# A change to a kernel

A Trainium2 kernel in Tile for eight cores. Each change is traced through the code before it is run; then its result is given, and at the end why.

## The inputs

From the reference program:

~~~python
kernel_name = 'mk_conv_seq_d2_conv_nchw384_70bf76'
~~~

The reference program's inputs, by name, type and shape, before any split over the cores:

~~~text
x: bfloat16 [8, 384, 32, 32]
L0_conv_w_qkv: bfloat16 [1152, 384]
L0_conv_b_qkv: bfloat16 [1152]
L0_conv_w_proj: bfloat16 [384, 384]
L0_conv_b_proj: bfloat16 [384]
L0_conv_g1: bfloat16 [384]
L0_conv_beta1: bfloat16 [384]
L0_conv_g2: bfloat16 [384]
L0_conv_beta2: bfloat16 [384]
L0_conv_w_fc1: bfloat16 [1536, 384]
L0_conv_b_fc1: bfloat16 [1536]
L0_conv_w_fc2: bfloat16 [384, 1536]
L0_conv_b_fc2: bfloat16 [384]
L1_conv_dw_w: bfloat16 [384, 1, 7, 7]
L1_conv_dw_b: bfloat16 [384]
L1_conv_ln_w: bfloat16 [384]
L1_conv_ln_b: bfloat16 [384]
L1_conv_w1: bfloat16 [384, 1536]
L1_conv_b1: bfloat16 [1536]
L1_conv_grn_gamma: bfloat16 [1536]
L1_conv_grn_beta: bfloat16 [1536]
L1_conv_w2: bfloat16 [1536, 384]
L1_conv_b2: bfloat16 [384]
~~~

## The kernel

This version passes the check below.

~~~python
from collections import deque
import concourse.bass as bass
from concourse import mybir
from concourse.libnrt import PhysicalAddress, get_dma_mask_from_physical, logical_to_physical_core_id
from concourse.masks import make_identity
BF = mybir.dt.bfloat16
F32 = mybir.dt.float32
I32 = mybir.dt.int32
ACT = mybir.ActivationFunctionType
OP = mybir.AluOpType
AX = mybir.AxisListType
ENG = mybir.EngineType
C = 384
HID = 1536
NT = 1024
HT = 512
SCALE = 48 ** -0.5
SAFE = 1e25
PW = 38
PR = 40
CHUNKS = ((0, 13), (13, 23), (23, 32))
def input_shard_spec():
    return {"x": (("core_a", "core_b", "hbm"), None, None, None)}
class Filler:
    def __init__(self):
        self.q = deque()
        self.budget = 0.0
        self.last = -100
    def add(self, cost, fn, dl, gap=0):
        self.q.append((cost, fn, dl, gap))
    def _pop(self, now):
        cost, fn, _, _ = self.q.popleft()
        fn()
        self.budget -= cost
        self.last = now
    def force(self, now):
        while any(u[2] <= now for u in self.q):
            self._pop(now)
    def pump(self, now):
        cum, need = 0.0, 0.0
        for cost, _, dl, _ in self.q:
            cum += cost
            need = max(need, cum / max(1, dl - now))
        self.budget = min(self.budget, 0.0) + need
        while self.q and self.budget > 0 and now - self.last >= self.q[0][3]:
            self._pop(now)
    def flush(self):
        while self.q:
            self._pop(0)
def kernel(tc, ins, outs):
    nc = tc.nc
    out = outs[0]
    V, S, G, T, SY = nc.vector, nc.scalar, nc.gpsimd, nc.tensor, nc.sync
    with tc.sbuf_pool(name="const", bufs=1) as cp, tc.sbuf_pool(name="main", bufs=1) as mp, \
            tc.tile_pool(name="dram", bufs=1, space=bass.MemoryType.DRAM) as dp:
        l0bg = tc.sbuf_pool(name="l0b", bufs=1, side="right")
        lb = l0bg.__enter__()
        l0ag = tc.sbuf_pool(name="l0a", bufs=1)
        la = l0ag.__enter__()
        pools = []
        def open_psum(name, **kw):
            g = tc.psum_pool(name=name, bufs=1, reuse_waits="tile")
            pools.append((g, g.__enter__(), kw))
        def close_psum():
            pools.pop()[0].__exit__(None, None, None)
        def mm(dt=F32):
            _, pool, kw = pools[-1]
            return pool.tile([128, 512], dt, name="mm", tag="mm", bufs=kw["mm"])
        open_psum("pa", mm=1)
        pa = pools[-1][1]
        x = mp.tile([128, 3, NT], BF, name="x")
        xin = ins["x"][0].rearrange("(t p) h w -> p t (h w)", p=128)
        stE = cp.tile([128, 128], BF, name="stE")
        V.memset(stE[:], 0.0)
        V.memset(stE[0:4, 48:49], 1.0)
        V.memset(stE[0:4, 112:113], 1.0)
        ones = cp.tile([128, 128], BF, name="ones")
        V.memset(ones[:], 1.0)
        bq = ins["L0_conv_b_qkv"]
        wqkv = la.tile([128, 3, 3 * C], BF, name="wqkv")
        wq_in = ins["L0_conv_w_qkv"]
        for q in range(2):
            SY.dma_start(out=x[:, :, q * 256:(q + 1) * 256], in_=xin[:, :, q * 256:(q + 1) * 256])
        S.dma_start(out=stE[8:11, :], in_=ins["L0_conv_g1"].rearrange("(t p) -> t p", p=128))
        S.dma_start(out=stE[11:14, :], in_=ins["L0_conv_beta1"].rearrange("(t p) -> t p", p=128))
        SY.dma_start_transpose(out=wqkv[:, :, C:2 * C], in_=wq_in[C:2 * C, :])
        SY.dma_start_transpose(out=wqkv[:, :, 0:C], in_=wq_in[0:C, :])
        for (r0, o0) in ((0, C), (4, 0)):
            G.dma_start(out=stE[r0:r0 + 4, :].rearrange("m (e s) -> m e s", s=64)[:, :, 0:48],
                        in_=bq[o0:o0 + C].rearrange("(m e d) -> m e d", e=2, d=48))
        SY.dma_start(out=x[:, :, HT:], in_=xin[:, :, HT:])
        SY.dma_start_transpose(out=wqkv[:, :, 2 * C:3 * C], in_=wq_in[2 * C:3 * C, :])
        S.preload_act_table_set("natural_log_exp_and_others")
        ident = cp.tile([128, 128], BF, name="ident")
        make_identity(nc, ident[:])
        epsc = {}
        for e in (1e-5, 1e-6):
            epsc[e] = cp.tile([128, 1], F32, name=f"eps{len(epsc)}")
            G.memset(epsc[e][:], e)
        wqk = la.tile([128, 3, 8, 2, 64], BF, name="wqk")
        for kt in range(3):
            G.memset(wqk[:, kt, :, :, 48:64], 0.0)
        vt = la.tile([128, 8, 8, 50], BF, name="vt")
        G.memset(vt[:, :, :, 48:50], 1.0)
        identf = cp.tile([128, 128], F32, name="identf")
        V.tensor_copy(out=identf[:], in_=ident[:])
        wproj = lb.tile([128, 3, C], BF, name="wproj")
        wf1 = lb.tile([128, 3, HID], BF, name="wf1")
        wf2 = lb.tile([128, 12, C], BF, name="wf2")
        w1 = cp.tile([128, 3, HID], BF, name="w1")
        w2 = cp.tile([128, 12, C], BF, name="w2")
        SY.dma_start_transpose(out=wproj[:], in_=ins["L0_conv_w_proj"][:, :])
        SY.dma_start_transpose(out=wf1[:], in_=ins["L0_conv_w_fc1"][:, :])
        SY.dma_start_transpose(out=wf2[:], in_=ins["L0_conv_w_fc2"][:, :])
        SY.dma_start(out=w1[:], in_=ins["L1_conv_w1"].rearrange("(t p) d -> p t d", p=128))
        SY.dma_start(out=w2[:], in_=ins["L1_conv_w2"].rearrange("(t p) d -> p t d", p=128))
        wsel = cp.tile([128, 12, 2, 7], BF, name="wsel")
        V.memset(wsel[:], 0.0)
        dw = ins["L1_conv_dw_w"].rearrange("(g c) o kh kw -> c g (o kh) kw", c=32)
        for s in range(4):
            for gy in range(2):
                if s + 4 * gy < 7:
                    SY.dma_start(out=wsel[32 * s:32 * s + 32, :, gy, :], in_=dw[:, :, s + 4 * gy, :])
        names = ["L0_conv_b_proj", "L0_conv_g2", "L0_conv_beta2", "L0_conv_b_fc1", "L0_conv_b_fc2", "L1_conv_dw_b",
                 "L1_conv_ln_w", "L1_conv_ln_b", "L1_conv_b1", "L1_conv_grn_gamma", "L1_conv_grn_beta", "L1_conv_b2"]
        vecin = {n: ins[n] for n in names}
        vecin["b_v"] = bq[2 * C:3 * C]
        names = ["b_v"] + names
        stA = cp.tile([128, 128], BF, name="stA")
        V.memset(stA[:], 0.0)
        col = {}
        r = 0
        for n in names:
            k = vecin[n].shape[0] // 128
            col[n] = r
            r += k
        yp = cp.tile([128, 3, PR, PW], BF, name="yp")
        def late_loads():
            for n in names:
                k = vecin[n].shape[0] // 128
                G.dma_start(out=stA[col[n]:col[n] + k, :], in_=vecin[n].rearrange("(t p) -> t p", p=128))
            G.memset(yp[:], 0.0)
        vecE = cp.tile([128, 32], F32, name="vecE")
        vecs = cp.tile([128, 128], F32, name="vecs")
        def vc(n, i):
            return vecs[:, col[n] + i: col[n] + i + 1]
        mask = cp.tile([128, 32], BF, name="mask")
        wc = cp.tile([128, 12, 14, 32], BF, name="wc")
        gbeta = cp.tile([128, 12], BF, name="gbeta")
        b2p = cp.tile([128, 3], F32, name="b2p")
        def late_vecs():
            tpA = mm(BF)
            T.transpose(tpA[:, 0:128], stA[:], ident[:])
            V.tensor_copy(out=vecs[:], in_=tpA[:, 0:128])
            V.tensor_copy(out=gbeta[:], in_=vecs[:, col["L1_conv_grn_beta"]:col["L1_conv_grn_beta"] + 12])
            G.tensor_tensor(out=mask[:], in0=ident[:, 0:32], in1=ident[:, 32:64], op=OP.add)
            G.tensor_tensor(out=mask[:], in0=mask[:], in1=ident[:, 64:96], op=OP.add)
            G.tensor_tensor(out=mask[:], in0=mask[:], in1=ident[:, 96:128], op=OP.add)
            for g in range(12):
                G.tensor_tensor(out=wc[:, g], in0=mask[:].unsqueeze(1).broadcast_to([128, 14, 32]),
                                in1=wsel[:, g].rearrange("p a b -> p (a b)").unsqueeze(2).broadcast_to([128, 14, 32]),
                                op=OP.mult)
        def emit_b2():
            ps = mm()
            for co in range(3):
                for k in range(12):
                    T.matmul(ps[:, co:co + 1], lhsT=w2[:, k, co * 128:(co + 1) * 128], rhs=gbeta[:, k:k + 1],
                             start=k == 0, stop=k == 11)
            V.tensor_tensor(out=b2p[:], in0=ps[:, 0:3], in1=vecs[:, col["L1_conv_b2"]:col["L1_conv_b2"] + 3], op=OP.add)
        def layernorm(n, src, dst, gcol, bcol, eps, alloc, act_help=False, split=False):
            st = {}
            def sums():
                st["ps"] = ps = alloc()
                for ct in range(3):
                    T.matmul(ps[:, 0:n], lhsT=ones[:], rhs=src(ct), start=ct == 0, stop=ct == 2)
                if not split:
                    cen()
            def cen():
                ps = st["ps"]
                st["xc"] = xc = mp.tile([128, 3, HT], BF, name="xc", tag="ln_xc", bufs=2)
                sq = mp.tile([128, 3, HT], BF, name="sq", tag="ln_sq", bufs=2)
                st["sq"] = sq
                for ct in range(3):
                    V.scalar_tensor_tensor(out=xc[:, ct, 0:n], in0=ps[:, 0:n], scalar=-1.0 / C, in1=src(ct), op0=OP.mult,
                                           op1=OP.add)
                    if act_help:
                        S.activation(out=sq[:, ct, 0:n], in_=xc[:, ct, 0:n], func=ACT.Square)
                    else:
                        V.tensor_tensor(out=sq[:, ct, 0:n], in0=xc[:, ct, 0:n], in1=xc[:, ct, 0:n], op=OP.mult)
            def sqs():
                st["ps2"] = ps2 = alloc()
                for ct in range(3):
                    T.matmul(ps2[:, 0:n], lhsT=ones[:], rhs=st["sq"][:, ct, 0:n], start=ct == 0, stop=ct == 2)
            def fin():
                xc, ps2 = st["xc"], st["ps2"]
                lnv = mp.tile([128, HT], F32, name="lnv", tag="ln_v", bufs=2)
                rs = mp.tile([128, HT], BF, name="rs", tag="ln_r", bufs=2)
                S.activation(out=lnv[:, 0:n], in_=ps2[:, 0:n], func=ACT.Ln, bias=epsc[eps][:], scale=1.0 / C)
                S.activation(out=rs[:, 0:n], in_=lnv[:, 0:n], func=ACT.Exp, scale=-0.5)
                for ct in range(3):
                    V.tensor_tensor(out=xc[:, ct, 0:n], in0=xc[:, ct, 0:n], in1=rs[:, 0:n], op=OP.mult)
                    if act_help and ct == 1:
                        S.activation(out=dst(ct), in_=xc[:, ct, 0:n], func=ACT.Identity, scale=gcol(ct), bias=bcol(ct))
                    else:
                        V.tensor_scalar(out=dst(ct), in0=xc[:, ct, 0:n], scalar1=gcol(ct), scalar2=bcol(ct), op0=OP.mult,
                                        op1=OP.add)
            return (sums, cen, sqs, fin) if split else (sums, sqs, fin)
        xn = mp.tile([128, 3, NT], BF, name="xn")
        qk = la.tile([128, 8, NT], BF, name="qk")
        h = lb.tile([128, 12, HT], BF, name="h")
        ot = lb.tile([128, 3, NT], BF, name="ot")
        otok = la.tile([128, 4, C], BF, name="otok")
        db = mp.tile([128, 2, 2, 4, 2, 4], F32, name="db")
        sl = [slice(0, HT), slice(HT, NT)]
        ordered = tc.manual_schedule(engines={ENG.PE, ENG.Activation, ENG.Pool})
        ordered.__enter__()
        wt = mm()
        def warm(n):
            for _ in range(n):
                T.matmul(wt[:].rearrange("p (a b) -> p a b", b=128), lhsT=ones[:],
                         rhs=ones[:].unsqueeze(1).broadcast_to([128, 4, 128]), start=True, stop=True)
        def al0():
            return pa.tile([128, 2, HT], F32, name="s", tag="s", bufs=3)[:, 0]
        def alo():
            return pa.tile([128, 512], F32, name="o", tag="o", bufs=1)
        def ln1(t, n, alloc, help_, split=False):
            return layernorm(n, lambda ct: x[:, ct, t:t + n], lambda ct: xn[:, ct, t:t + n],
                             lambda ct: vecE[:, 8 + ct:9 + ct], lambda ct: vecE[:, 11 + ct:12 + ct], 1e-5, alloc, help_, split)
        def wqk_copy(m, eng):
            o0 = 96 * m
            for kt in range(3):
                eng(out=wqk[:, kt, m, :, 0:48], in_=wqkv[:, kt, o0:o0 + 96].rearrange("p (e d) -> p e d", d=48))
        la1, lb1, lc1 = ln1(0, 256, al0, True), ln1(256, 256, al0, True), ln1(HT, HT, alo, False, True)
        warm(5)
        la1[0]()
        lb1[0]()
        warm(2)
        la1[1]()
        lb1[1]()
        tpE = pa.tile([128, 2, HT], BF, name="s", tag="s", bufs=3)
        T.transpose(tpE[:, 0, 0:128], stE[:], ident[:])
        V.tensor_copy(out=vecE[:], in_=tpE[:, 0, 0:32])
        dve_order = tc.manual_schedule(engines={ENG.DVE})
        lc1[0]()
        dve_order.__enter__()
        la1[2]()
        lb1[2]()
        for m in (4, 0, 5, 1, 6, 2, 7, 3):
            wqk_copy(m, G.tensor_copy)
        late_loads()
        warm(5)
        def qk_part(m, t, n, alloc=mm):
            ps = alloc()
            for kt in range(3):
                T.matmul(ps[:, 0:n], lhsT=wqk[:, kt, m].rearrange("p e d -> p (e d)"), rhs=xn[:, kt, t:t + n], start=kt == 0,
                         stop=kt == 2)
            bcol = (m - 4) if m >= 4 else 4 + m
            V.tensor_scalar(out=qk[:, m, t:t + n], in0=ps[:, 0:n], scalar1=vecE[:, bcol:bcol + 1], scalar2=None, op0=OP.add)
        def qk_unit(m, f):
            qk_part(m, f * HT, HT)
        def v_unit(t):
            ps = mm()
            for kt in range(3):
                T.matmul(ps[:, 0:C], lhsT=xn[:, kt, t * 128:(t + 1) * 128], rhs=wqkv[:, kt, 2 * C:3 * C],
                         start=kt == 0, stop=kt == 2)
            V.tensor_copy(out=vt[:, t, :, 0:48], in_=ps[:, 0:C].rearrange("p (h d) -> p h d", h=8))
        qk_part(4, 0, 256, al0)
        warm(3)
        qk_part(4, 256, 256, al0)
        warm(2)
        qk_unit(0, 0)
        lc1[1]()
        dve_order.__exit__(None, None, None)
        def fallback(qb):
            with tc.For_i(0, 4, hint_engines=()) as p:
                kc = la.tile([128, NT], BF, name="kc", tag="kc", bufs=1)
                qc = la.tile([128, HT], BF, name="qc", tag="qc", bufs=1)
                vcur = la.tile([128, 8, 2, 50], BF, name="vcur", tag="vcur", bufs=1)
                V.tensor_copy(out=kc[:], in_=qk[:, bass.ds(p + 4, 1), :].rearrange("p o n -> p (o n)"))
                V.tensor_copy(out=qc[:], in_=qk[:, bass.ds(p, 1), sl[qb]].rearrange("p o n -> p (o n)"))
                V.tensor_copy(out=vcur[:], in_=vt[:, :, bass.ds(p * 2, 2), :])
                rm = la.tile([128, 8], F32, name="rm", tag="rm", bufs=1)
                for e in range(2):
                    hp = slice(64 * e, 64 * e + 48)
                    for t in range(4):
                        two = la.tile([128, 2], F32, name="two", tag="two", bufs=2)
                        for kh in range(2):
                            ps = mm()
                            T.matmul(ps[:], lhsT=qc[hp, t * 128:(t + 1) * 128], rhs=kc[hp, sl[kh]], start=True, stop=True)
                            V.tensor_reduce(out=two[:, kh:kh + 1], in_=ps[:], axis=AX.X, op=OP.max)
                        V.tensor_reduce(out=rm[:, e * 4 + t:e * 4 + t + 1], in_=two[:], axis=AX.X, op=OP.max, negate=True)
                ps = mm()
                T.transpose(ps[0:8, 0:128], rm[:], identf[:])
                rmT = la.tile([8, 128], BF, name="rmT", tag="rmT", bufs=1)
                V.tensor_copy(out=rmT[:], in_=ps[0:8, 0:128])
                for e in range(2):
                    SY.dma_start(out=qc[64 * e + 48:64 * e + 49, :].rearrange("o (t q) -> o t q", t=4),
                                 in_=rmT[4 * e:4 * e + 4, :])
                for e in range(2):
                    hp = slice(64 * e, 64 * e + 49)
                    Pf = la.tile([128, 8, HT], BF, name="Pf", tag="Pf", bufs=1)
                    for kt in range(8):
                        ps = mm()
                        T.matmul(ps[:], lhsT=kc[hp, kt * 128:(kt + 1) * 128], rhs=qc[hp, :], start=True, stop=True)
                        S.activation(out=Pf[:, kt], in_=ps[:], func=ACT.Exp, scale=SCALE)
                    o = mm()
                    ov = o[:].rearrange("p (q d) -> p q d", d=128)
                    for q in range(4):
                        for kt in range(8):
                            T.matmul(ov[:, q, 0:49], lhsT=Pf[:, kt, q * 128:(q + 1) * 128],
                                     rhs=vcur[:, kt, e, 0:49],
                                     start=kt == 0, stop=kt == 7)
                    rf = la.tile([128, 4, 1], F32, name="rf", tag="rf", bufs=2)
                    V.reciprocal(out=rf[:], in_=ov[:, :, 48:49])
                    V.tensor_tensor(out=otok[:, :, bass.ds(p * 96 + e * 48, 48)], in0=ov[:, :, 0:48],
                                    in1=rf[:].broadcast_to([128, 4, 48]), op=OP.mult)
        def av_groups(qb, p, P):
            o = pa.tile([128, 2, 4, 64], F32, name="o", tag="o", bufs=1)
            for e in range(2):
                for q in range(4):
                    for kt in range(8):
                        T.matmul(o[:, e, q, 0:49], lhsT=P[:, kt, e, q * 128:(q + 1) * 128],
                                 rhs=vt[:, kt, 2 * p + e, 0:49], start=kt == 0, stop=kt == 7)
                    if e == 0 or q < 3:
                        yield
            V.tensor_copy(out=db[:, qb, 0, p], in_=o[:, :, :, 48])
            V.reciprocal(out=db[:, qb, 1, p], in_=db[:, qb, 0, p])
            for e in range(2):
                V.tensor_tensor(out=otok[:, :, p * 96 + e * 48:p * 96 + e * 48 + 48], in0=o[:, e, :, 0:48],
                                in1=db[:, qb, 1, p, e].unsqueeze(2).broadcast_to([128, 4, 48]), op=OP.mult)
        def flag_max(qb):
            dm = mp.tile([128, 1], F32, name=f"dm{qb}")
            V.tensor_reduce(out=dm[:], in_=db[:, qb].rearrange("p k a e q -> p (k a e q)"), axis=AX.X, op=OP.max)
            return dm
        def flag_calc(qb, dm):
            nT = mm()
            T.transpose(nT[0:1, 0:128], dm[:], identf[:])
            nm2 = mp.tile([1, 1], F32, name=f"nm{qb}")
            V.tensor_reduce(out=nm2[:], in_=nT[0:1, 0:128], axis=AX.X, op=OP.max)
            flag = mp.tile([1, 1], I32, name=f"flag{qb}")
            V.tensor_scalar(out=flag[:], in0=nm2[:], scalar1=SAFE, scalar2=None, op0=OP.is_gt)
            return flag
        def guard(qb, flag):
            fv = nc.values_load(flag[0:1, 0:1], engines=[ENG.PE, ENG.Activation, ENG.DVE, ENG.SP, ENG.Pool], min_val=0, max_val=1,
                                skip_runtime_bounds_check_because="a comparison result")
            with tc.If(fv != 0):
                fallback(qb)
        def o_transpose(qb, ct):
            tp = mm(BF)
            for q in range(4):
                T.transpose(tp[:, q * 128:(q + 1) * 128], otok[:, q, ct * 128:(ct + 1) * 128], ident[:])
            V.tensor_scalar(out=ot[:, ct, sl[qb]], in0=tp[:], scalar1=vc("b_v", ct), scalar2=None, op0=OP.add)
        def proj(f, co):
            ps = mm()
            for kt in range(3):
                T.matmul(ps[:], lhsT=wproj[:, kt, co * 128:(co + 1) * 128], rhs=ot[:, kt, sl[f]], start=kt == 0, stop=kt == 2)
            V.scalar_tensor_tensor(out=x[:, co, sl[f]], in0=ps[:], scalar=vc("L0_conv_b_proj", co), in1=x[:, co, sl[f]],
                                   op0=OP.add, op1=OP.add)
        def fc1(f, m, alloc):
            ps = alloc()
            for kt in range(3):
                T.matmul(ps[:], lhsT=wf1[:, kt, m * 128:(m + 1) * 128], rhs=xn[:, kt, sl[f]], start=kt == 0, stop=kt == 2)
            return ps
        def fc1_pre(m, alloc=mm):
            ps = fc1(0, m, alloc)
            V.tensor_scalar(out=h[:, m], in0=ps[:], scalar1=vc("L0_conv_b_fc1", m), scalar2=None, op0=OP.add)
        def fc2(f, co):
            ps = mm()
            for k in range(12):
                T.matmul(ps[:], lhsT=wf2[:, k, co * 128:(co + 1) * 128], rhs=h[:, k], start=k == 0, stop=k == 11)
            V.scalar_tensor_tensor(out=yp[:, co, 3 + 16 * f:19 + 16 * f, 3:35],
                                   in0=ps[:].rearrange("p (r w) -> p r w", w=32), scalar=vc("L0_conv_b_fc2", co),
                                   in1=x[:, co, sl[f]].rearrange("p (r w) -> p r w", w=32), op0=OP.add, op1=OP.add)
        def ln2(f, alloc):
            return layernorm(HT, lambda ct: x[:, ct, sl[f]], lambda ct: xn[:, ct, sl[f]],
                             lambda ct: vc("L0_conv_g2", ct), lambda ct: vc("L0_conv_beta2", ct), 1e-5, alloc)
        fl = Filler()
        fl.add(0.8, lambda: qk_unit(5, 0), 3)
        fl.add(0.8, lambda: qk_unit(1, 0), 4)
        fl.add(0.8, lc1[2], 4)
        fl.add(0.0, lc1[3], 4)
        for t in range(4):
            fl.add(0.6, lambda t=t: v_unit(t), 8, 1)
        fl.add(0.8, lambda: qk_unit(4, 1), 8)
        fl.add(0.8, lambda: qk_unit(5, 1), 12)
        for t in range(4, 8):
            fl.add(0.6, lambda t=t: v_unit(t), 12)
        for p in range(2, 4):
            fl.add(0.8, lambda p=p: qk_unit(4 + p, 0), 8 * p)
            fl.add(0.8, lambda p=p: qk_unit(p, 0), 8 * p)
            fl.add(0.8, lambda p=p: qk_unit(4 + p, 1), 8 * p + 4)
        fl.add(0.3, late_vecs, 26)
        for p in range(4):
            fl.add(0.8, lambda p=p: qk_unit(p, 1), 32 + 2 * p)
        slots = [(s, kt) for k0 in (0, 4) for s in (0, 1) for kt in range(k0, k0 + 4)]
        slots += [(s, kt) for s in range(2, 8) for kt in range(8)]
        avs = {12 + i: (0, 2) for i in range(4)}
        for s in range(1, 7):
            for i in range(1, 8):
                avs[8 * (s + 1) + i] = (s, 2 if i == 4 else 1)
        for i in range(1, 8):
            avs[32 + i] = (3, 2 if i < 5 else 0)
        Ps, avg = {}, {}
        for now2 in range(0, 64, 2):
            sts = []
            fl.force(now2 + 1)
            for now in (now2, now2 + 1):
                st, kt = slots[now]
                qb, p = st // 4, st % 4
                if st not in Ps:
                    Ps[st] = la.tile([128, 8, 2, HT], BF, name="P", tag="P", bufs=2)
                    avg[st] = av_groups(qb, p, Ps[st])
                s = pa.tile([128, 2, HT], F32, name="s", tag="s", bufs=3)
                sts.append(s)
                for e in range(2):
                    T.matmul(s[:, e], lhsT=qk[64 * e:64 * e + 48, 4 + p, kt * 128:(kt + 1) * 128],
                             rhs=qk[64 * e:64 * e + 48, p, sl[qb]], start=True, stop=True)
            for now, s in zip((now2, now2 + 1), sts):
                S.activation(out=Ps[slots[now][0]][:, slots[now][1]], in_=s[:], func=ACT.Exp, scale=SCALE)
            fl.pump(now2)
            for now in (now2, now2 + 1):
                if now in avs:
                    for _ in range(avs[now][1]):
                        next(avg[avs[now][0]], None)
            fl.pump(now2 + 1)
            now = now2
            if now == 36:
                dm = flag_max(0)
            if now == 38:
                flag0 = flag_calc(0, dm)
            if now == 42:
                guard(0, flag0)
                for ct in range(3):
                    fl.add(0.3, lambda ct=ct: o_transpose(0, ct), 44)
                for co in range(3):
                    fl.add(0.8, lambda co=co: proj(0, co), 47, 1 if co == 0 else 0)
                a, b, c = ln2(0, mm)
                fl.add(0.8, a, 49, 1)
                fl.add(0.8, b, 52, 3)
                fl.add(0.0, c, 53, 1)
                for m in range(6):
                    fl.add(0.8, lambda m=m: fc1_pre(m), 64, 3 if m == 0 else 0)
        fl.flush()
        def fc1_gelu(f, m, alloc):
            ps = fc1(f, m, alloc)
            S.activation(out=h[:, m], in_=ps[:], func=ACT.Gelu, bias=vc("L0_conv_b_fc1", m))
        fc1_pre(6, mm)
        for _ in avg[7]:
            pass
        dm = flag_max(1)
        close_psum()
        open_psum("pb", mm=8)
        fc1_pre(7, mm)
        fc1_pre(8, mm)
        flag1 = flag_calc(1, dm)
        for m in range(9, 12):
            fc1_pre(m, mm)
        guard(1, flag1)
        S.preload_act_table_set("gelu_and_others")
        for i in range(4):
            S.activation(out=h[:, 3 * i:3 * i + 3], in_=h[:, 3 * i:3 * i + 3], func=ACT.Gelu)
        S.preload_act_table_set("natural_log_exp_and_others")
        for ct in range(3):
            o_transpose(1, ct)
        for co in range(3):
            proj(1, co)
        a, b, c = ln2(1, mm)
        a()
        fc2(0, 0)
        b()
        c()
        S.preload_act_table_set("gelu_and_others")
        fc2(0, 1)
        fc2(0, 2)
        D = dp.tile([C, PR * PW], BF, name="ypd")
        Dw = D[:].rearrange("(t p) n -> p t n", p=128)
        Dr = D[:].rearrange("(g c) n -> c g n", c=32)
        def ypd_write(co, r0, r1):
            SY.dma_start(out=Dw[:, co, r0 * PW:r1 * PW], in_=yp[:, co, r0:r1].rearrange("p r w -> p (r w)"))
        l0ag.__exit__(None, None, None)
        l1ag = tc.sbuf_pool(name="l1a", bufs=1)
        qa = l1ag.__enter__()
        ccA = qa.tile([128, 12, 17 * PW], BF, name="ccA")
        ccB = qa.tile([128, 12, 23 * PW], BF, name="ccB")
        G.memset(ccA[96:128, :, 16 * PW:17 * PW], 0.0)
        for co in range(3):
            ypd_write(co, 0, 19)
        for s in range(4):
            nr = 17 if s < 3 else 16
            SY.dma_start(out=ccA[32 * s:32 * s + 32, :, 0:nr * PW], in_=Dr[:, :, s * PW:(s + nr) * PW])
        for m in range(12):
            fc1_gelu(1, m, mm)
        for co in range(3):
            fc2(1, co)
            ypd_write(co, 19, PR)
        for (c0, c1) in ((13, 27), (27, 36)):
            for s in range(4):
                SY.dma_start(out=ccB[32 * s:32 * s + 32, :, (c0 - 13) * PW:(c1 - 13) * PW],
                             in_=Dr[:, :, (c0 + s) * PW:(c1 + s) * PW])
        z = qa.tile([128, 3, NT], BF, name="z")
        y1 = qa.tile([128, 12, NT], BF, name="y1")
        gss = mp.tile([128, 12, 3], F32, name="gss")
        def conv(ci, ct):
            r0, r1 = CHUNKS[ci]
            n = (r1 - r0) * 32
            src, base = (ccA, 0) if ci == 0 else (ccB, 13)
            ps = mm()
            for gi in range(14):
                gy, dx = gi // 7, gi % 7
                for j in range(4):
                    sv = src[:, ct * 4 + j, :].rearrange("p (r w) -> p r w", w=PW)
                    a0 = r0 - base + 4 * gy
                    T.matmul(ps[32 * j:32 * j + 32, 0:n], lhsT=wc[:, ct * 4 + j, gi, :],
                             rhs=sv[:, a0:a0 + r1 - r0, dx:dx + 32],
                             start=gi == 0, stop=gi == 13, tile_position=(0, 32 * j))
            V.tensor_scalar(out=z[:, ct, r0 * 32:r1 * 32], in0=ps[:, 0:n], scalar1=vc("L1_conv_dw_b", ct), scalar2=None, op0=OP.add)
        def ln3(ci):
            r0, r1 = CHUNKS[ci]
            t = slice(r0 * 32, r1 * 32)
            return layernorm((r1 - r0) * 32, lambda ct: z[:, ct, t], lambda ct: xn[:, ct, t],
                             lambda ct: vc("L1_conv_ln_w", ct), lambda ct: vc("L1_conv_ln_b", ct), 1e-6, mm)
        def w1_mm(ci, m):
            r0, r1 = CHUNKS[ci]
            n = (r1 - r0) * 32
            ps = mm()
            for kt in range(3):
                T.matmul(ps[:, 0:n], lhsT=w1[:, kt, m * 128:(m + 1) * 128], rhs=xn[:, kt, r0 * 32:r1 * 32], start=kt == 0, stop=kt == 2)
            return ps
        def w1_act(ci, m, ps):
            r0, r1 = CHUNKS[ci]
            n = (r1 - r0) * 32
            S.activation(out=y1[:, m, r0 * 32:r1 * 32], in_=ps[:, 0:n], func=ACT.Gelu, bias=vc("L1_conv_b1", m))
            junk = mp.tile([128, HT], BF, name="junk", tag="junk", bufs=3)
            ys, acc = y1[:, m, r0 * 32:r1 * 32], gss[:, m, ci:ci + 1]
            if ci < 2 and m % 3 == 1:
                jp = mp.tile([128, HT], BF, name="junkp", tag="junkp", bufs=2)
                G.tensor_tensor(out=jp[:, 0:n], in0=ys, in1=ys, op=OP.mult)
                V.tensor_scalar(out=junk[:, 0:n], in0=jp[:, 0:n], scalar1=1.0, scalar2=0.0, op0=OP.mult, op1=OP.add, accum_out=acc)
            else:
                V.scalar_tensor_tensor(out=junk[:, 0:n], in0=ys, scalar=1.0, in1=ys, op0=OP.mult, op1=OP.mult, accum_out=acc)
        lnA, lnB, lnC = ln3(0), ln3(1), ln3(2)
        for ct in range(3):
            conv(0, ct)
        S.preload_act_table_set("natural_log_exp_and_others")
        conv(1, 0)
        lnA[0]()
        conv(1, 1)
        lnA[1]()
        lnA[2]()
        conv(1, 2)
        conv(2, 0)
        lnB[0]()
        conv(2, 1)
        lnB[1]()
        lnB[2]()
        conv(2, 2)
        pend = [(m, w1_mm(0, m)) for m in range(2)]
        lnC[0]()
        pend += [(m, w1_mm(0, m)) for m in range(2, 5)]
        lnC[1]()
        lnC[2]()
        S.preload_act_table_set("gelu_and_others")
        for (m, ps) in pend:
            w1_act(0, m, ps)
        for m in range(5, 12):
            w1_act(0, m, w1_mm(0, m))
        for ci in (1, 2):
            for m in range(12):
                w1_act(ci, m, w1_mm(ci, m))
        emit_b2()
        gs = mp.tile([128, 12], F32, name="gs")
        V.tensor_reduce(out=gs[:], in_=gss[:], axis=AX.X, op=OP.add)
        gx = mp.tile([128, 12], F32, name="gx")
        gsum = mp.tile([128, 1], F32, name="gsum")
        S.preload_act_table_set("sqrt_and_others")
        S.activation(out=gx[:], in_=gs[:], func=ACT.Sqrt, accum_out=gsum[:])
        onesf = cp.tile([128, 128], F32, name="onesf")
        G.memset(onesf[:], 1.0 / HID)
        ps = mm()
        T.matmul(ps[:, 0:1], lhsT=onesf[:], rhs=gsum[:], start=True, stop=True)
        gd = mp.tile([128, 1], F32, name="gd")
        V.tensor_scalar(out=gd[:], in0=ps[:, 0:1], scalar1=1e-6, scalar2=None, op0=OP.add)
        V.reciprocal(out=gd[:], in_=gd[:])
        gsc = mp.tile([128, 12], F32, name="gsc")
        V.scalar_tensor_tensor(out=gsc[:], in0=gx[:], scalar=gd[:], in1=vecs[:, col["L1_conv_grn_gamma"]:col["L1_conv_grn_gamma"] + 12],
                               op0=OP.mult, op1=OP.mult)
        V.tensor_scalar(out=gsc[:], in0=gsc[:], scalar1=1.0, scalar2=None, op0=OP.add)
        for k in range(12):
            if k % 3 == 2:
                S.mul(out=w2[:, k], in_=w2[:, k], mul=gsc[:, k:k + 1])
            else:
                V.tensor_scalar(out=w2[:, k], in0=w2[:, k], scalar1=gsc[:, k:k + 1], scalar2=None, op0=OP.mult)
        ordered.__exit__(None, None, None)
        l0bg.__exit__(None, None, None)
        l1bg = tc.sbuf_pool(name="l1b", bufs=1, side="right")
        qp = l1bg.__enter__()
        recv = qp.tile([128, 6, 7, HT], BF, name="recv")
        ob = qp.tile([128, 6, HT], BF, name="ob")
        def chip_pa(arm, rank):
            node = arm.pa.node_id
            lg = arm.logical - arm.logical % 8 + rank
            return PhysicalAddress.from_phys(logical_to_physical_core_id(lg, node, trn_type="TRN2"), node)
        pieces = [(0, 0, 256), (0, 256, 256)] + [(i, 0, HT) for i in range(1, 6)]
        with tc.collective(replica_groups=[list(range(8))], shared_outs=[recv[:]], sems=len(pieces)) as cl:
            for pi, (i, off, n) in enumerate(pieces):
                hf, co = i // 3, i % 3
                t0 = hf * HT + off
                r0, nr = t0 // 32, n // 32
                ps = mm()
                for k in range(12):
                    T.matmul(ps[:, 0:n], lhsT=w2[:, k, co * 128:(co + 1) * 128], rhs=y1[:, k, t0:t0 + n], start=k == 0, stop=k == 11)
                V.scalar_tensor_tensor(out=ob[:, i, off:off + n].rearrange("p (r w) -> p r w", w=32),
                                       in0=ps[:, 0:n].rearrange("p (r w) -> p r w", w=32), scalar=b2p[:, co:co + 1],
                                       in1=yp[:, co, 3 + r0:3 + r0 + nr, 3:35], op0=OP.add, op1=OP.add)
                ov = out[:, co * 128:(co + 1) * 128, r0:r0 + nr, :].rearrange("b p h w -> p b (h w)")
                for arm in tc.SwitchCoreId([ENG.Pool, ENG.SP]):
                    rk = arm.logical % 8
                    pa0 = chip_pa(arm, 0)
                    if rk:
                        cl.remote_dma(recv[:, i, rk - 1, off:off + n], ob[:, i, off:off + n], remote_sem=cl.sems[pi], pid=pa0.pnc,
                                      routing_id=pa0.rid, dma_engine_mask=get_dma_mask_from_physical(arm.pa.phys, pa0.phys))
                    else:
                        if pi == 0:
                            cl.wait_entry_barrier(synchronizes=[recv[:]])
                        tot = 0
                        for q in range(1, 8):
                            tot += bin(get_dma_mask_from_physical(chip_pa(arm, q).phys, pa0.phys)).count("1")
                        SY.dma_start(out=ov[:, 0:1], in_=ob[:, i:i + 1, off:off + n])
                        cl.wait_inc(cl.sems[pi], tot, acquire=[recv[:, i, :, off:off + n]])
                        SY.dma_start(out=ov[:, 1:8], in_=recv[:, i, :, off:off + n])
        l1bg.__exit__(None, None, None)
        l1ag.__exit__(None, None, None)
        close_psum()
~~~

## The check

Each version is built for the chip and then run in the instruction-level simulator with its race detector on. The run must end, and the outputs must be finite and agree with the reference within bounds. A version can fail by a data race, a semaphore race, a deadlock, NaN or inf, wrong values, a read of memory that it has not written, or a refusal by the build. The simulator fills memory that was never written with NaN and refuses most reads of bytes that still belong to an earlier tile. Tile gives a tile its slot at its first write; tiles of one tag take their slots in the order in which the code first writes them, while other ready work may be reordered; a deadlock over slots is found when the kernel is built.

## Change 1, to the kernel above

~~~diff
--- before.py
+++ after.py
@@ -36,13 +36,14 @@
     def force(self, now):
         while any(u[2] <= now for u in self.q):
             self._pop(now)
-    def pump(self, now):
+    def pump(self, now, most):
         cum, need = 0.0, 0.0
         for cost, _, dl, _ in self.q:
             cum += cost
             need = max(need, cum / max(1, dl - now))
         self.budget = min(self.budget, 0.0) + need
-        while self.q and self.budget > 0 and now - self.last >= self.q[0][3]:
+        while self.q and self.budget > 0 and most > 0 and now - self.last >= self.q[0][3]:
+            most -= self.q[0][0] > 0
             self._pop(now)
     def flush(self):
         while self.q:
@@ -191,12 +192,15 @@
                 st["ps2"] = ps2 = alloc()
                 for ct in range(3):
                     T.matmul(ps2[:, 0:n], lhsT=ones[:], rhs=st["sq"][:, ct, 0:n], start=ct == 0, stop=ct == 2)
-            def fin():
-                xc, ps2 = st["xc"], st["ps2"]
-                lnv = mp.tile([128, HT], F32, name="lnv", tag="ln_v", bufs=2)
+            def rstd():
+                ps2 = st["ps2"]
+                lnv = mp.tile([128, HT], F32, name="lnv", tag="ln_v", bufs=1)
                 rs = mp.tile([128, HT], BF, name="rs", tag="ln_r", bufs=2)
                 S.activation(out=lnv[:, 0:n], in_=ps2[:, 0:n], func=ACT.Ln, bias=epsc[eps][:], scale=1.0 / C)
                 S.activation(out=rs[:, 0:n], in_=lnv[:, 0:n], func=ACT.Exp, scale=-0.5)
+                st["rs"] = rs
+            def apply():
+                xc, rs = st["xc"], st["rs"]
                 for ct in range(3):
                     V.tensor_tensor(out=xc[:, ct, 0:n], in0=xc[:, ct, 0:n], in1=rs[:, 0:n], op=OP.mult)
                     if act_help and ct == 1:
@@ -204,7 +208,10 @@
                     else:
                         V.tensor_scalar(out=dst(ct), in0=xc[:, ct, 0:n], scalar1=gcol(ct), scalar2=bcol(ct), op0=OP.mult,
                                         op1=OP.add)
-            return (sums, cen, sqs, fin) if split else (sums, sqs, fin)
+            def fin():
+                rstd()
+                apply()
+            return (sums, cen, sqs, fin, rstd, apply) if split else (sums, sqs, fin)
         xn = mp.tile([128, 3, NT], BF, name="xn")
         qk = la.tile([128, 8, NT], BF, name="qk")
         h = lb.tile([128, 12, HT], BF, name="h")
@@ -230,25 +237,29 @@
             o0 = 96 * m
             for kt in range(3):
                 eng(out=wqk[:, kt, m, :, 0:48], in_=wqkv[:, kt, o0:o0 + 96].rearrange("p (e d) -> p e d", d=48))
-        la1, lb1, lc1 = ln1(0, 256, al0, True), ln1(256, 256, al0, True), ln1(HT, HT, alo, False, True)
+        la1, lb1, lc1 = ln1(0, 256, al0, True, True), ln1(256, 256, al0, True, True), ln1(HT, HT, alo, False, True)
         warm(5)
         la1[0]()
+        la1[1]()
         lb1[0]()
+        lb1[1]()
         warm(2)
-        la1[1]()
-        lb1[1]()
+        la1[2]()
+        lb1[2]()
         tpE = pa.tile([128, 2, HT], BF, name="s", tag="s", bufs=3)
         T.transpose(tpE[:, 0, 0:128], stE[:], ident[:])
+        la1[4]()
         V.tensor_copy(out=vecE[:], in_=tpE[:, 0, 0:32])
+        lb1[4]()
         dve_order = tc.manual_schedule(engines={ENG.DVE})
         lc1[0]()
         dve_order.__enter__()
-        la1[2]()
-        lb1[2]()
+        la1[5]()
+        lb1[5]()
         for m in (4, 0, 5, 1, 6, 2, 7, 3):
             wqk_copy(m, G.tensor_copy)
         late_loads()
-        warm(5)
+        warm(6)
         def qk_part(m, t, n, alloc=mm):
             ps = alloc()
             for kt in range(3):
@@ -259,15 +270,13 @@
         def qk_unit(m, f):
             qk_part(m, f * HT, HT)
         def v_unit(t):
-            ps = mm()
+            ps = alo()
             for kt in range(3):
                 T.matmul(ps[:, 0:C], lhsT=xn[:, kt, t * 128:(t + 1) * 128], rhs=wqkv[:, kt, 2 * C:3 * C],
                          start=kt == 0, stop=kt == 2)
             V.tensor_copy(out=vt[:, t, :, 0:48], in_=ps[:, 0:C].rearrange("p (h d) -> p h d", h=8))
         qk_part(4, 0, 256, al0)
-        warm(3)
         qk_part(4, 256, 256, al0)
-        warm(2)
         qk_unit(0, 0)
         lc1[1]()
         dve_order.__exit__(None, None, None)
@@ -298,18 +307,19 @@
                                  in_=rmT[4 * e:4 * e + 4, :])
                 for e in range(2):
                     hp = slice(64 * e, 64 * e + 49)
-                    Pf = la.tile([128, 8, HT], BF, name="Pf", tag="Pf", bufs=1)
-                    for kt in range(8):
-                        ps = mm()
-                        T.matmul(ps[:], lhsT=kc[hp, kt * 128:(kt + 1) * 128], rhs=qc[hp, :], start=True, stop=True)
-                        S.activation(out=Pf[:, kt], in_=ps[:], func=ACT.Exp, scale=SCALE)
                     o = mm()
                     ov = o[:].rearrange("p (q d) -> p q d", d=128)
-                    for q in range(4):
+                    for qh in range(2):
+                        Pf = la.tile([128, 8, 256], BF, name="Pf", tag="Pf", bufs=1)
                         for kt in range(8):
-                            T.matmul(ov[:, q, 0:49], lhsT=Pf[:, kt, q * 128:(q + 1) * 128],
-                                     rhs=vcur[:, kt, e, 0:49],
-                                     start=kt == 0, stop=kt == 7)
+                            ps = mm()
+                            T.matmul(ps[:, 0:256], lhsT=kc[hp, kt * 128:(kt + 1) * 128], rhs=qc[hp, qh * 256:(qh + 1) * 256],
+                                     start=True, stop=True)
+                            S.activation(out=Pf[:, kt], in_=ps[:, 0:256], func=ACT.Exp, scale=SCALE)
+                        for q in range(2):
+                            for kt in range(8):
+                                T.matmul(ov[:, 2 * qh + q, 0:49], lhsT=Pf[:, kt, q * 128:(q + 1) * 128],
+                                         rhs=vcur[:, kt, e, 0:49], start=kt == 0, stop=kt == 7)
                     rf = la.tile([128, 4, 1], F32, name="rf", tag="rf", bufs=2)
                     V.reciprocal(out=rf[:], in_=ov[:, :, 48:49])
                     V.tensor_tensor(out=otok[:, :, bass.ds(p * 96 + e * 48, 48)], in0=ov[:, :, 0:48],
@@ -379,51 +389,51 @@
         fl.add(0.8, lambda: qk_unit(1, 0), 4)
         fl.add(0.8, lc1[2], 4)
         fl.add(0.0, lc1[3], 4)
-        for t in range(4):
-            fl.add(0.6, lambda t=t: v_unit(t), 8, 1)
+        fl.add(0.6, lambda: v_unit(0), 6, 1)
+        fl.add(0.6, lambda: v_unit(1), 6)
         fl.add(0.8, lambda: qk_unit(4, 1), 8)
+        fl.add(0.6, lambda: v_unit(2), 10)
         fl.add(0.8, lambda: qk_unit(5, 1), 12)
-        for t in range(4, 8):
-            fl.add(0.6, lambda t=t: v_unit(t), 12)
-        for p in range(2, 4):
-            fl.add(0.8, lambda p=p: qk_unit(4 + p, 0), 8 * p)
-            fl.add(0.8, lambda p=p: qk_unit(p, 0), 8 * p)
-            fl.add(0.8, lambda p=p: qk_unit(4 + p, 1), 8 * p + 4)
-        fl.add(0.3, late_vecs, 26)
+        fl.add(0.6, lambda: v_unit(3), 14)
+        fl.add(0.6, lambda: v_unit(4), 14)
+        fl.add(0.8, lambda: qk_unit(6, 0), 16)
+        fl.add(0.6, lambda: v_unit(5), 16)
+        fl.add(0.8, lambda: qk_unit(2, 0), 16)
+        fl.add(0.6, lambda: v_unit(6), 18)
+        fl.add(0.6, lambda: v_unit(7), 18)
+        fl.add(0.8, lambda: qk_unit(6, 1), 20)
+        fl.add(0.8, lambda: qk_unit(7, 0), 24)
+        fl.add(0.8, lambda: qk_unit(3, 0), 24)
+        fl.add(0.3, late_vecs, 28)
+        fl.add(0.8, lambda: qk_unit(7, 1), 28)
         for p in range(4):
-            fl.add(0.8, lambda p=p: qk_unit(p, 1), 32 + 2 * p)
+            fl.add(0.8, lambda p=p: qk_unit(p, 1), 32 + 3 * p)
         slots = [(s, kt) for k0 in (0, 4) for s in (0, 1) for kt in range(k0, k0 + 4)]
         slots += [(s, kt) for s in range(2, 8) for kt in range(8)]
-        avs = {12 + i: (0, 2) for i in range(4)}
-        for s in range(1, 7):
-            for i in range(1, 8):
-                avs[8 * (s + 1) + i] = (s, 2 if i == 4 else 1)
-        for i in range(1, 8):
-            avs[32 + i] = (3, 2 if i < 5 else 0)
+        av_at = [a + i // 2 for a in (18, 23, 28, 33) for i in range(8)] + [a + i for a in (41, 50) for i in range(8)]
+        av_at += [59 + i // 2 for i in range(8)]
+        avs = {}
+        for i, at in enumerate(av_at):
+            avs.setdefault(at, []).append(i // 8)
         Ps, avg = {}, {}
-        for now2 in range(0, 64, 2):
+        for now in range(0, 64, 2):
             sts = []
-            fl.force(now2 + 1)
-            for now in (now2, now2 + 1):
-                st, kt = slots[now]
+            fl.force(now + 1)
+            for st, kt in slots[now:now + 2]:
                 qb, p = st // 4, st % 4
                 if st not in Ps:
-                    Ps[st] = la.tile([128, 8, 2, HT], BF, name="P", tag="P", bufs=2)
+                    Ps[st] = la.tile([128, 8, 2, HT], BF, name="P", tag="P", bufs=3)
                     avg[st] = av_groups(qb, p, Ps[st])
                 s = pa.tile([128, 2, HT], F32, name="s", tag="s", bufs=3)
                 sts.append(s)
                 for e in range(2):
                     T.matmul(s[:, e], lhsT=qk[64 * e:64 * e + 48, 4 + p, kt * 128:(kt + 1) * 128],
                              rhs=qk[64 * e:64 * e + 48, p, sl[qb]], start=True, stop=True)
-            for now, s in zip((now2, now2 + 1), sts):
-                S.activation(out=Ps[slots[now][0]][:, slots[now][1]], in_=s[:], func=ACT.Exp, scale=SCALE)
-            fl.pump(now2)
-            for now in (now2, now2 + 1):
-                if now in avs:
-                    for _ in range(avs[now][1]):
-                        next(avg[avs[now][0]], None)
-            fl.pump(now2 + 1)
-            now = now2
+            for (st, kt), s in zip(slots[now:now + 2], sts):
+                S.activation(out=Ps[st][:, kt], in_=s[:], func=ACT.Exp, scale=SCALE)
+            fl.pump(now + 1, 2 if now < 18 else 1)
+            for a in avs.get(now, []) + avs.get(now + 1, []):
+                next(avg[a], None)
             if now == 36:
                 dm = flag_max(0)
             if now == 38:
@@ -431,29 +441,27 @@
             if now == 42:
                 guard(0, flag0)
                 for ct in range(3):
-                    fl.add(0.3, lambda ct=ct: o_transpose(0, ct), 44)
+                    fl.add(0.3, lambda ct=ct: o_transpose(0, ct), 48 + ct)
                 for co in range(3):
-                    fl.add(0.8, lambda co=co: proj(0, co), 47, 1 if co == 0 else 0)
+                    fl.add(0.8, lambda co=co: proj(0, co), 54)
                 a, b, c = ln2(0, mm)
-                fl.add(0.8, a, 49, 1)
-                fl.add(0.8, b, 52, 3)
-                fl.add(0.0, c, 53, 1)
-                for m in range(6):
-                    fl.add(0.8, lambda m=m: fc1_pre(m), 64, 3 if m == 0 else 0)
+                fl.add(0.8, a, 56, 1)
+                fl.add(0.8, b, 60, 3)
+                fl.add(0.0, c, 62, 1)
         fl.flush()
         def fc1_gelu(f, m, alloc):
             ps = fc1(f, m, alloc)
             S.activation(out=h[:, m], in_=ps[:], func=ACT.Gelu, bias=vc("L0_conv_b_fc1", m))
-        fc1_pre(6, mm)
+        fc1_pre(0, mm)
         for _ in avg[7]:
             pass
         dm = flag_max(1)
         close_psum()
         open_psum("pb", mm=8)
-        fc1_pre(7, mm)
-        fc1_pre(8, mm)
+        for m in range(1, 6):
+            fc1_pre(m, mm)
         flag1 = flag_calc(1, dm)
-        for m in range(9, 12):
+        for m in range(6, 12):
             fc1_pre(m, mm)
         guard(1, flag1)
         S.preload_act_table_set("gelu_and_others")
@@ -530,7 +538,7 @@
             r0, r1 = CHUNKS[ci]
             n = (r1 - r0) * 32
             S.activation(out=y1[:, m, r0 * 32:r1 * 32], in_=ps[:, 0:n], func=ACT.Gelu, bias=vc("L1_conv_b1", m))
-            junk = mp.tile([128, HT], BF, name="junk", tag="junk", bufs=3)
+            junk = mp.tile([128, HT], BF, name="junk", tag="junk", bufs=2)
             ys, acc = y1[:, m, r0 * 32:r1 * 32], gss[:, m, ci:ci + 1]
             if ci < 2 and m % 3 == 1:
                 jp = mp.tile([128, HT], BF, name="junkp", tag="junkp", bufs=2)
~~~

### Trace

1. Hunks in order.
- `pump` takes `most`, a cap on costed pops.
- `fin` is split into `rstd` and `apply`; tag `ln_v` goes from 2 to 1 buffer.
- The opening order of `la1`/`lb1` changes, and so do the warm counts.
- `v_unit` moves from tag `mm` to tag `o` (1 bank).
- `fallback`: `Pf` becomes `[128, 8, 256]`, `o = mm()` moves up, and a `qh` loop wraps the scores and the AV matmuls.
- New filler deadlines, new `av_at`, tag `P` goes from 2 to 3 buffers.
- Later deadlines for `o_transpose`, `proj` and `ln2`; `fc1_pre` is moved later; `junk` goes from 3 to 2.

2. `pump`. The single remaining call is `fl.pump(now + 1, 2 if now < 18 else 1)`, so the signature matches. `force` still pops from the front while any deadline is due, so a tighter cap delays a unit only to its deadline.

3. Opening order. Tag `s` has 3 buffers. First writes: la1 sums (slot 0), lb1 sums (1), la1 squares (2), lb1 squares (0 again), `tpE` (1 again). Slot 0 is last read by `la1[1]()`, slot 1 by `lb1[1]()`, both issued earlier. The next tiles, from `qk_part(4, 0, 256, al0)`, follow `la1[4]` and the `vecE` copy. Does `apply` read `vecE` too early? `la1[5]()` comes after `V.tensor_copy(out=vecE[:]...`, which closes that. With one `ln_v`, lb1's Ln waits for la1's Exp, which is earlier on Activation. `ln_r` and `ln_xc` have two slots; lc1's use comes after both applies. `wt` is last written by `warm(6)`, and the next `mm` tile is in `qk_unit(0, 0)`, with no warm after it.

4. `v_unit` on tag `o`. Could a `v_unit` fall between the first and last write of an `av_groups` tile and block PE? Group 0 starts at 18. In iteration 18, `fl.force(19)` pops every unit with deadline 18 that is still queued, so `v_unit(6)` and `v_unit(7)` are out before the avs loop. The lc1 tiles on `o` come earlier in the queue, and `lc1[3]` precedes `v_unit(0)`. This also puts all eight `vt` writes before the first AV read.

5. Query and key deadlines. Slot 0 is stage 0; stage 1 begins at 4 (units due 3 and 4); key halves are needed at 8 and 12 (due 8 and 12). Stage 2 starts at 16 with m=6 and m=2 due 16, second half due 20. Stage 3 starts at 24, due 24 and 28. Stages 4 to 7 at 32, 40, 48, 56 need units due 32, 35, 38, 41. All precede their reads.

6. AV schedule. `av_groups` has 7 yields, so the eighth `next` runs the last group and the evacuation; `av_at` gives eight per stage. Stage 0 runs over 18..21, stage 1 over 23..26, stage 2 over 28..31, stage 3 over 33..36, stage 4 over 41..48, stage 5 over 50..57, stage 6 over 59..62. Groups on tag `o` never overlap. P slots: stage 3 (24) reuses stage 0 (done 21), stage 4 (32) stage 1 (26), stage 5 (40) stage 2 (31), stage 6 (48) stage 3 (36), stage 7 (56) stage 4 (48). `flag_max(0)` at 36 comes after stage 3's evacuation in the same iteration.

7. `otok` is shared by both query halves. Does stage 4's evacuation in iteration 48 overwrite columns 0:96 before `o_transpose(0, 0)` reads them? That unit is due 48, and `force(49)` pops it before the avs. ct 1 is due 49 and is popped with it. ct 2 (columns 256:384) is due 50, before stage 6 writes 192:288 at 62. Closed.

8. SBUF, bytes per partition, with 32-byte rounding.
- `cp`: 41536.
- `mp`: x, xn, ln_xc, ln_sq 4 × 6144 = 24576; ln_v 2048; ln_r 2048; db 512; junk 2048; junkp 2048; small tiles 608. Total 33888.
- `lb`: 2304 + 9216 + 9216 + 12288 + 6144 = 39168.
- `la`: wqkv 6912, wqk 6144, vt 6400, qk 16384, otok 3072, P 49152, kc 2048, qc 1024, vcur 1600, Pf 4096, small 416. Total 97248.
- Sum 211840. The Trainium skill's SBUF page gives about 208 KiB usable, so about 1,000 bytes remain. It fits, narrowly. The later `l1a` pool needs 67200 in place of 97248.

9. `fallback` and tag `mm`. The first guard is issued at `if now == 42: guard(0, flag0)`, while the open pool is `open_psum("pa", mm=1)`; the pool's 8 banks are 3 × 2 for `s`, 1 for `o`, 1 for `mm`. So `mm()` has exactly one slot there. Trace for e = 0:
- `o = mm()` makes the tile; it takes no slot until its first write.
- qh = 0: eight `ps = mm()` tiles are written by PE and read by `S.activation(out=Pf[:, kt]...)`, each freed before the next.
- qh = 0, q = 0, kt = 0: `T.matmul(ov[:, 2 * qh + q, 0:49]...` is the first write of `o`. It takes the single slot. Columns for q = 0, 1 are filled.
- qh = 1, kt = 0: `ps = mm()`, then `T.matmul(ps[:, 0:256]...` needs a slot of tag `mm`. The only one is held by `o`.
- `o` is released after its last accessor: `V.reciprocal(out=rf[:], in_=ov[:, :, 48:49])` and the two-operand multiply after it. Those read `ov` for q = 2, 3, written by PE matmuls that read the second `Pf`, which the Exp fills from the blocked `ps`.

10. Does any reordering break this cycle? The chain is ps(qh=1) → release of `o` → reciprocal → ov matmuls q = 2, 3 → Pf → ps(qh=1). Every link is a data dependency or the slot, so no schedule helps; PE is also in `tc.manual_schedule`. Taking the slot at the `tile()` call would only block sooner, at qh = 0. In the old code all `Pf` scores preceded the first write of `o`, and no `mm` tile came in between. That the branch is seldom taken does not help, because its body is scheduled at build.

11. The rest. `guard(1, flag1)` runs under `mm=8`, where `o` and `ps` coexist. In the tail, `fc1_pre(0..11)` writes all of `h` before the Gelu loop, and `fl.flush()` puts `ln2`'s last part ahead of `fc1_pre(0, mm)`. `junk` with two buffers has DVE as its only writer and no later reader.

12. Weighing. The schedule, the shared `o` tag and the `otok` deadlines close, and space fits with about 1,000 bytes left, a minor doubt. The certain fault is the slot cycle on tag `mm` inside `fallback(0)`, in every schedule, met when the kernel is built. The forecast is a deadlock.

Verdict before the run: it deadlocks (chance of passing: 4 in 100).

### Result

The version deadlocked.

~~~text
concourse.bass_interp.DeadlockException: Deadlock detected!
Tile mm_1089 (needed by I-1090, InstMatmult from kernel.py::316) is waiting for a slot of tag 'mm' (without tag= or offset=, a tile's tag is its name) of pool 'pa' (bufs=1); all of that tag's slots are held by mm_1046.
If the tiles on a line above must be live at the same time, raise bufs= for their tag or give some of them another tag.
Core 0, ins I-1091, InstActivation from kernel.py::318 deadlocked waiting for instruction I-1090, InstMatmult from kernel.py::316 to complete in instruction I-1091
Core 0, ins I-1093, InstMatmult from kernel.py::316 deadlocked waiting for instruction I-1090, InstMatmult from kernel.py::316 to start in instruction I-1093
Core 0, ins I-1094, InstActivation from kernel.py::318 deadlocked waiting for instruction I-1093, InstMatmult from kernel.py::316 to complete in instruction I-1094
Core 0, ins I-1094, InstActivation from kernel.py::318 deadlocked waiting for instruction I-1091, InstActivation from kernel.py::318 to start in instruction I-1094
Core 0, ins I-1096, InstMatmult from kernel.py::316 deadlocked waiting for instruction I-1093, InstMatmult from kernel.py::316 to start in instruction I-1096
Core 0, ins I-1097, InstActivation from kernel.py::318 deadlocked waiting for instruction I-1094, InstActivation from kernel.py::318 to start in instruction I-1097
Core 0, ins I-1099, InstMatmult from kernel.py::316 deadlocked waiting for instruction I-109
~~~

## Trying a fix

Step 9 found this fault. The waiting tile mm_1089, needed by I-1090 at line 316, is its second-half score tile `ps`; the holder mm_1046 is `o`, in pool 'pa' with bufs=1. Evacuating each half before the next half's scores removes the overlap.

~~~diff
--- before.py
+++ after.py
@@ -308,6 +308,4 @@
                 for e in range(2):
                     hp = slice(64 * e, 64 * e + 49)
-                    o = mm()
-                    ov = o[:].rearrange("p (q d) -> p q d", d=128)
                     for qh in range(2):
                         Pf = la.tile([128, 8, 256], BF, name="Pf", tag="Pf", bufs=1)
@@ -317,12 +315,14 @@
                                      start=True, stop=True)
                             S.activation(out=Pf[:, kt], in_=ps[:, 0:256], func=ACT.Exp, scale=SCALE)
+                        o = mm()
+                        ov = o[:, 0:256].rearrange("p (q d) -> p q d", d=128)
                         for q in range(2):
                             for kt in range(8):
-                                T.matmul(ov[:, 2 * qh + q, 0:49], lhsT=Pf[:, kt, q * 128:(q + 1) * 128],
+                                T.matmul(ov[:, q, 0:49], lhsT=Pf[:, kt, q * 128:(q + 1) * 128],
                                          rhs=vcur[:, kt, e, 0:49], start=kt == 0, stop=kt == 7)
-                    rf = la.tile([128, 4, 1], F32, name="rf", tag="rf", bufs=2)
-                    V.reciprocal(out=rf[:], in_=ov[:, :, 48:49])
-                    V.tensor_tensor(out=otok[:, :, bass.ds(p * 96 + e * 48, 48)], in0=ov[:, :, 0:48],
-                                    in1=rf[:].broadcast_to([128, 4, 48]), op=OP.mult)
+                        rf = la.tile([128, 2, 1], F32, name="rf", tag="rf", bufs=2)
+                        V.reciprocal(out=rf[:], in_=ov[:, :, 48:49])
+                        V.tensor_tensor(out=otok[:, 2 * qh:2 * qh + 2, bass.ds(p * 96 + e * 48, 48)], in0=ov[:, :, 0:48],
+                                        in1=rf[:].broadcast_to([128, 2, 48]), op=OP.mult)
         def av_groups(qb, p, P):
             o = pa.tile([128, 2, 4, 64], F32, name="o", tag="o", bufs=1)
~~~

Each half now writes eight score tiles, then `o`, and DVE reads `o` before the next `ps` needs the one slot, so no cycle remains on `mm`. `Pf` is unchanged and `rf` does not grow, so the spare bytes, about 1,000, stay. The two halves write rows 0:2 and 2:4 of `otok`. The doubt left is a second fault in the new filler schedule or in the space count, hidden by the deadlock. Chance of passing: 86 in 100.

The patched version passed the check.

The run confirms that evacuating each half frees the one `mm` slot in time and that the build ends; the patched version was not run on a chip. It cures the fault. It gives up one accumulator for four q blocks: the reciprocal and multiply now run once per half. Whether the check's input takes the fallback branch is not shown, so its values there stay unproven.

## Why change 1 failed

The rule comes from the check's text and the message: a tile holds its slot from first write to last use, and tiles live at the same time need separate slots. Before the change the accumulator came last in each pass over `e`, so one slot sufficed.

On a chip. The build stops while the instructions are being ordered, so no program exists and nothing reaches a chip.

The trace in hindsight. The forecast was right, and by the right cause. Steps 9 and 10 decided it, and both hold.

One figure is false, without effect: step 8 gives 67200 bytes for `l1a`, but `ccA` (15504) and `ccB` (20976) each round up by 16, so with its own 32-byte rounding the pool needs 67232, still far below 97248. Step 11 also credits the wrong call, again without effect: the last part of `ln2` is due 62, so `fl.force(63)` has popped it by iteration 62 at the latest, and `fl.flush()` finds nothing left in the queue. Recounted: 3 × 2 + 1 + 1 = 8 banks, seven yields, and 41536 + 33888 + 39168 + 97248 = 211840 bytes, about 1,000 under about 212,800.

The doubt about space in step 12 is settled by the patched version: it only shrinks `rf` from 16 to 8 bytes, which round to the same 32. Step 6 lists stage 4 over 41..48 without noting that its `o` tile spans the guard at 42; this is harmless while the fallback stays on tag `mm`.

To carry over. When a loop is split into passes around one accumulator, check whether a tile of the accumulator's tag is first written between its first write and its last read, counting the tag's buffers in the pool open at each call. When moving it to another tag, check which tile of that tag is live at the call.
